# A change to a kernel

A Trainium2 kernel in raw Bass. Each change is traced through the code before it is run; then its result is given, and at the end why.

## The inputs

From the reference program:

~~~python
kernel_name = 'mk_vit_tower_d1_tok_img512_r4_8607b3'
~~~

The reference program's inputs, by name, type and shape:

~~~text
x: float32 [128, 3, 64, 64]
L0_tok_w: float32 [128, 768]
L0_tok_b: float32 [128]
L0_attn_qkv_w: float32 [384, 128]
L0_attn_proj_w: float32 [128, 128]
L0_attn_proj_b: float32 [128]
L0_ffn_router_w: float32 [128, 8]
L0_ffn_router_b: float32 [8]
L0_ffn_Wi: float32 [8, 128, 512]
L0_ffn_Wh: float32 [8, 128, 512]
L0_ffn_b: float32 [8, 512]
L0_ffn_Wo: float32 [8, 128, 128]
L0_ffn_bo: float32 [8, 128]
~~~

## The kernel

This version passes the check below. Parts that the changes do not touch are left out, as marked.

~~~python
from contextlib import ExitStack
import concourse.bass as bass
from concourse import mybir
ALU = mybir.AluOpType
ACT = mybir.ActivationFunctionType
AX_X = mybir.AxisListType.X
F32 = mybir.dt.float32
F16 = mybir.dt.float16
I32 = mybir.dt.int32
P = 128
IMAGES = 128
PATCHES = 16
TOKENS = IMAGES * PATCHES
KCH = 6
DH = 16
EXPERTS, TOPK = 8, 2
GATES = 4 * P
ROW_TILES = 4
SUPER = ROW_TILES * P
NSUPER = TOKENS // SUPER
TILES = NSUPER * ROW_TILES
STREAMS = 2
ROUNDS = NSUPER // STREAMS
# ... lines 24 to 26 left out
LINKS = 72
BIG = 3.0e38
TINY = 2.0 ** -100
W_TOP = 16.0
SUM_SCALE = 2.0 ** -10
EXPONENT = 0x7F800000
# ... lines 33 to 38 stand in the diff
BODIES = IMAGES // UNROLL
C_IDENT = 0
C_BAND = 128
C_OWN = 160
C_RANK = 166
C_COLS = 174
def vit_moe_lstm_kernel(nc, patches, tok_w, tok_b, qkv_w, proj_w, proj_b, router_w, router_b,
                        w_in, w_hid, gate_b, w_out, out_b, consts, out):
    with ExitStack() as ctx:
        def sb(name, shape, dt=F32):
            return ctx.enter_context(nc.sbuf_tensor(name, shape, dt))
        def sem(name):
            return ctx.enter_context(nc.semaphore(name))
# ... lines 52 to 59 stand in the diff
        tokb = sb("tokb", [P, 1])
        qkvw = sb("qkvw", [P, 3, P])
# ... lines 62 to 66 left out
        w16 = sb("w16", [P, EXPERTS, 4, GATES], F16)
        sums = sb("sums", [P, 2, EXPERTS])
# ... lines 69 to 75 stand in the diff
        sizes = {"pt": KCH * SUPER, "hT": SUPER, "h1": SUPER, "xn": SUPER, "xnT": SUPER, "qT": SUPER,
                 "kx": 2 * SUPER, "vt": SUPER, "s_a": SUPER, "s_b": SUPER, "s_e": SUPER, "s_p": SUPER,
                 "axT": 2 * SUPER, "oT": SUPER}
        work = sb("work", [P, sum(sizes.values())])
        B = []
        for flat in (work[:, :], mix[:, :, :].rearrange("p e n -> p (e n)")):
            at, one = 0, {}
# ... lines 83 to 95 left out
        logits = sb("logits", [P, TILES, EXPERTS])
        rt = sb("rt", [P, 8, TILES])
        xm = sb("xm", [P, 2, 2, SEQ], F16)
        h16 = sb("h16", [P, 2, 2, SEQ], F16)
        hc = sb("hc", [P, SEQ])
        base = mix[:, :, :].rearrange("p e n -> p (e n)")[:, sum(sizes.values()):sum(sizes.values()) + EXPERTS * GATES]
        base = base.rearrange("p (e n) -> p e n", e=EXPERTS)
# ... lines 103 to 126 stand in the diff
            heads = quads[z][:, :, 0:256].rearrange("p j (t h q) -> p h j t q", t=ROW_TILES, h=2)
            return ([heads[:, h] for h in range(2)],
# ... lines 129 to 133 left out
        def _(sp):
# ... lines 135 to 148 left out
            sp.dma_start(rb_sb[:, :], router_b.partition_broadcast(P)).then_inc(S["w_small_in"], 16)
            sp.dma_start(w32[:, :, 0, :], w_in.rearrange("e p n -> p e n")).then_inc(S["w_in_in"], 16)
            sp.dma_start(base, w_in[:, BIAS_ROW, :].partition_broadcast(P)).then_inc(S["w_in_in"], 16)
            sp.dma_start(w32[:, :, 1, :], w_hid.rearrange("e p n -> p e n")).then_inc(S["w_hid_in"], 16)
            for z in range(STREAMS):
# ... lines 154 to 160 stand in the diff
                src = scr_m[2 * n:2 * n + 2, :, :].rearrange("s k b -> (s k b)")
                sp.dma_start(mst[:, half, :], src.partition_broadcast(P)).then_inc(pair["m_in"][half], 16)
            def load_weights(n, half):
                src = scr_c[2 * n:2 * n + 2, :, :].rearrange("s k b -> (s k b)")
                sp.dma_start(cst_s[:, half, :], src.partition_broadcast(P)).then_inc(pair["c_in"][half], 16)
            def store_tile(t):
                sp.wait_ge(S["y_ready"], t + 1)
# ... lines 168 to 191 stand in the diff
                        sp.wait_ge(pair["hc_done"][1], s + 2)
                        load_weights(n, half)
# ... lines 194 to 199 left out
        def _(pe):
            def tiles(z, bank):
                return [quads[z][:, bank, t * P:(t + 1) * P] for t in range(ROW_TILES)]
# ... lines 203 to 217 left out
                                  start=c == 0, stop=c == KCH - 1)
                m.then_inc(pair["embedded"][z], 1)
# ... lines 220 to 230 stand in the diff
                    turn_rows(z, 1, [B[z]["hT"][:, t * P:(t + 1) * P] for t in range(ROW_TILES)], "h1_tr")
                warm_up(0, 3, 4)
# ... lines 233 to 243 left out
                for z in range(STREAMS):
# ... lines 245 to 248 left out
                    for t in range(ROW_TILES):
                        for c in range(4):
                            for j in range(4):
                                tok = slice(t * P + 32 * j, t * P + 32 * j + 32)
                                m = pe.matmul(quads[z][32 * j:32 * j + 32, c, t * 64:(t + 1) * 64],
# ... lines 254 to 261 stand in the diff
                if last:
                    warm_up(1, 3, KCH)
# ... lines 264 to 283 left out
                    m.then_inc(pair["proj_ready"][z], 1)
# ... lines 285 to 322 stand in the diff
                    if n == 0:
# ... lines 324 to 330 left out
                if n == 2:
                    m.then_inc(pair["gates_ready"][g], 1)
            def turn(g, s):
                pe.wait_ge(pair["row_ready"][g], s + 1)
# ... lines 335 to 377 stand in the diff
                if s + 2 < IMAGES:
                    from_inputs(0, s + 2, 1 - par, (0,))
# ... lines 380 to 383 left out
        def _(act):
# ... lines 385 to 402 left out
            def weights_high(first, count):
                act.wait_ge(S["scale_ready"], 1)
# ... lines 405 to 418 stand in the diff
                    own_head(z, B[z]["kx"][:, 1, :], quads[z][:, 1, :], 1).then_inc(pair["kx_ready"][z], 1)
                for z in range(STREAMS):
                    act.wait_ge(pair["scores_ready"][z], i + 1)
                    s_all = quads[z][:, :, 0:256].rearrange("p c (r i k) -> p c r i k", i=2, k=PATCHES)
                    for n, dst in enumerate(("s_b", "s_e")):
                        ins = own_head(z, B[z][dst].rearrange("p (c r k) -> p c r k", c=4, k=PATCHES),
                                       s_all[:, :, :, n, :], n + 2)
                    ins.then_inc(pair["split_ready"][z], 1)
                for w in range(2):
# ... lines 428 to 435 stand in the diff
                        ins = own_head(z, B[z]["ax"].rearrange("p (r k) -> p r k", k=32)
                                       [:, :, n * PATCHES:(n + 1) * PATCHES],
                                       B[z]["s_p"].rearrange("p (r k) -> p r k", k=PATCHES), n + 2)
                    ins.then_inc(pair["ax_ready"][z], 1)
                if not last:
                    embedding(1, i + 1)
                for z in range(STREAMS):
# ... lines 443 to 451 stand in the diff
                    act.activation(h2[:, bass.ds((i * STREAMS + z) * ROW_TILES, ROW_TILES), :], B[z]["h1"], ACT.Copy)
                for z in range(STREAMS):
                    copy(z, i, "xn2_tr", B[z]["xnT"], 1, "xn2T_ready")
                    act.wait_ge(pair["xn2T_ready"][z], i + 1)
                    act.activation(xT[:, 0, bass.ds((i * STREAMS + z) * SUPER, SUPER)], B[z]["xnT"], ACT.Copy
# ... lines 457 to 469 stand in the diff
                    act.wait_ge(pair["gates_ready"][g], s + 1)
                act.activation(gt[:, g, gates], gate_bank[g][par][:, gates], ACT.Tanh, scale=unscaled
                               ).then_inc(pair[ready][g], 1)
            def cell_tanh(g, s):
                act.wait_ge(pair["c_ready"][g], s + 1)
                act.activation(thc[:, g, :], gt[:, g, 4 * P:5 * P], ACT.Tanh, scale=0.5
                               ).then_inc(pair["thc_ready"][g], 1)
            def state_high(g, s):
                act.wait_ge(pair["tr_ready"][g], s + 1)
                act.activation(h16[:, s % 2, 0, g * HALF:(g + 1) * HALF], turned[g][:, 0:P], ACT.Copy
                               ).then_inc(pair["h_ready"][g], 1)
            IFG, O = slice(0, 3 * P), slice(3 * P, 4 * P)
            act.wait_ge(S["power_done"], 5)
            act.reg_load(unscaled, unscale.bitcast(I32)[0:1, :])
            for s in range(IMAGES):
                par, end = s % 2, s == IMAGES - 1
                gate_tanh(0, s, par, IFG, "ifg_ready")
                gate_tanh(0, s, par, O, "o_ready")
# ... lines 488 to 490 left out
                gate_tanh(1, s, par, IFG, "ifg_ready")
                if not end:
# ... lines 493 to 498 stand in the diff
            dve.wait_ge(S["w_small_in"], 16 * 6)
            def weights_power():
                dve.wait_ge(S["sums_ready"], 1)
                top, power, inverse = (scl[:, n:n + 1] for n in range(3))
                dve.tensor_reduce(top, sums[:, 1, :], AX_X, ALU.max).then_inc(S["power_done"], 1)
# ... lines 504 to 513 left out
                dve.tensor_scalar(scale, inverse, W_TOP, None, ALU.mult).then_inc(S["scale_ready"], 1)
            def weights_low(first, count):
                for e in range(first, first + count):
                    dve.wait_ge(S["scale_ready"], 1)
                    dve.wait_ge(S["high_ready"], e + 1)
# ... lines 519 to 524 stand in the diff
                    if before[z] is not None:
                        done, per_round, n = before[z]
                        dve.wait_ge(done, i * per_round + n)
                    if after is not None:
                        dve.wait_ge(pair[after][z], i * times[0] + times[1])
                    ins = op(z)
# ... lines 531 to 553 left out
                def stt(out, a, s1, b, op0, op1):
# ... lines 555 to 561 stand in the diff
                            dve.wait_ge(pair["h2_ready"][z], i + 1)
                        else:
                            dve.wait_ge(pair[after][z], i + 1)
                        for t in range(ROW_TILES):
                            count[0] += 1
                            dve.bn_stats(bn[:, z, t, :], rows(z, t)).then_inc(S["dve_done"], 1)
                        before[z] = (S["dve_done"], LINKS, count[0])
# ... lines 569 to 588 stand in the diff
                            dve.wait_ge(pair[copied][z], i + 1)
                        for t in range(ROW_TILES):
                            ins = ts(B[z]["xn"][:, t, :], B[z]["h1"][:, t, :], st[:, z, 0, t:t + 1],
                                     st[:, z, 4, t:t + 1], ALU.subtract, ALU.mult)
                            if t % 2 == 1:
                                ins.then_inc(pair[ready][z], 1)
                        before[z] = (pair[ready][z], 2, 2)
                def keys(a):
                    return a.rearrange("p (r k) -> p r k", k=PATCHES)
                def per_row(z, n):
# ... lines 599 to 612 stand in the diff
                    one(z, lambda z: tt(keys(B[z]["s_b"]), keys(B[z]["s_a"]), band, ALU.add))
# ... lines 614 to 619 left out
                for w in range(2):
# ... lines 621 to 623 left out
                    dst = "s_p" if w == 0 else "s_e"
# ... lines 625 to 627 left out
                            shift(z, 1)
# ... lines 629 to 637 stand in the diff
                    ins.then_inc(pair["oT_ready"][z], 1)
# ... lines 639 to 699 stand in the diff
                                         in0=gt[:, g, 0:2 * P].rearrange("p (a u) -> p a u", u=P), scalar=1.0,
                                         in1=gt[:, g, 2 * P:].rearrange("p (a u) -> p a u", a=2)[:, :, 0:P],
                                         op0=ALU.add, op1=ALU.mult).then_inc(pair["prod_ready"][g], 1)
# ... lines 703 to 707 left out
            def cols(g):
                return slice(g * HALF, (g + 1) * HALF)
# ... lines 710 to 717 left out
            def weighted_state(g, s):
                half, in_half = s // 2 % 2, s % 2
                dve.wait_ge(pair["c_in"][half], (s // 4 + 1) * 16)
                if s == IMAGES - 1:
                    dve.wait_ge(pair["tr_ready"][g], s + 1)
                dve.wait_ge(pair["mixed"][g], s + 1)
# ... lines 724 to 747 stand in the diff
                state_row(0, s)
# ... lines 749 to 760 left out
                    state_low(1, s)
# ... lines 762 to 774 stand in the diff
                pool.memset(h16[:, :, 1, g * HALF:(g + 1) * HALF], 0.0).then_inc(pair["low_ready"][g], 1)
            for par in range(2):
                pool.memset(xm[:, par, 0, :], 2.0).then_inc(S["ones_ready"], 1)
                pool.memset(xm[:, par, 1, :], 0.0).then_inc(S["ones_ready"], 1)
# ... lines 779 to 785 left out
            for e in range(EXPERTS):
                cell_gate = w32[:, e, :, 2 * P:3 * P]
                pool.tensor_scalar(cell_gate, cell_gate, 2.0, None, ALU.mult).then_inc(S["cell_ready"], 1)
            pool.wait_ge(S["w_out_in"], 32)
            pool.tensor_scalar(bo2[:, :], bo2[:, :], 2.0, None, ALU.mult).then_inc(S["ones_ready"], 1)
# ... lines 791 to 796 stand in the diff
                at = s % (2 * UNROLL) * PATCHES
                pool.tensor_tensor(ring[:, 4 * g:4 * g + 4, at:at + PATCHES], by_choice[:, :, 0, :],
                                   by_choice[:, :, 1, :], ALU.add).then_inc(pair["mixed"][g], 1)
# ... lines 800 to 818 left out
    for n, scale in enumerate((DH ** -0.5, 1.0, 0.5)):
# ... lines 820 to 852 left out
~~~

## The check

Each version is built for the chip and then run in the instruction-level simulator with its race detector on. The run must end, and the outputs must be finite and agree with the reference within bounds. A version can fail by a data race, a semaphore race, a deadlock, NaN or inf, wrong values, a read of memory that it has not written, or a refusal by the build. The simulator fills memory that was never written with NaN and refuses most reads of bytes that still belong to an earlier tile.

## Change 1, to the kernel above

~~~diff
--- before.py
+++ after.py
@@ -33,6 +33,9 @@
 TWICE_BIAS = float(254 << 23)
 IN_HI, IN_LO, HID_HI, HID_LO = range(4)
 BIAS_ROW = P - 1
+TABLES = {2: 22, 3: 28}
+ROUTE_EXP = 13
+LATE_BIAS = 8
 SEQ = EXPERTS * TOPK * PATCHES
 HALF = SEQ // 2
 UNROLL = P // PATCHES
@@ -52,8 +55,9 @@
         quads = [ctx.enter_context(nc.psum_tensor(f"quad{z}", [P, 4, 512], F32)) for z in range(2)]
         gate_bank = [[quads[0][:, 2 * g + par, :] for par in range(2)] for g in range(2)]
         turned = [quads[1][:, g, :] for g in range(2)]
+        router_bank = [quads[1][:, 2 + z, 0:ROW_TILES * EXPERTS] for z in range(2)]
         y_bank = [quads[1][:, 2 + n, 0:P] for n in range(2)]
-        bias_bank = [quads[1][:, n, :] for n in range(NSUPER)]
+        bias_bank = [quads[0][:, 3, :], quads[0][:, 0, :]]
         cst = sb("cst", [P, C_COLS])
         ident = cst[:, C_IDENT:C_IDENT + P]
         tokw = sb("tokw", [P, KCH, P])
@@ -69,7 +73,7 @@
         scl = sb("scl", [P, 5])
         scale, unscale = scl[:, 3:4], scl[:, 4:5]
         wo = sb("wo", [P, EXPERTS, P])
-        bo2 = sb("bo2", [2 * EXPERTS, P])
+        bo2 = sb("bo2", [P, P])
         h2 = sb("h2", [P, TILES, P])
         xT = sb("xT", [P, 2, TOKENS], F16)
         mix = sb("mix", [P, EXPERTS, TOKENS])
@@ -103,24 +107,27 @@
         ring = mix[:, :, :].rearrange("p e n -> p (e n)")[:, 0:2 * EXPERTS * P].rearrange("p (e n) -> p e n", e=EXPERTS)
         gt = work[:, 0:12 * P].rearrange("p (g n) -> p g n", g=2)
         prod = work[:, 12 * P:16 * P].rearrange("p (g n) -> p g n", g=2)
-        cst_s = work[:, 16 * P:16 * P + 4 * SEQ].rearrange("p (h n) -> p h n", h=2)
-        h_row = work[:, 25 * P:27 * P].rearrange("p (g n) -> p g n", g=2)
-        thc = work[:, 29 * P:31 * P].rearrange("p (g n) -> p g n", g=2)
-        mst = work[:, 31 * P:35 * P].bitcast(F16).rearrange("p (h n) -> p h n", h=2)
-        ck = work[:, 35 * P:39 * P].rearrange("p (t n) -> p t n", t=TILES)
-        ckT = work[0:2 * SEQ // PATCHES, 39 * P:55 * P]
-        maskT = work[0:2 * SEQ // PATCHES, 55 * P:63 * P].bitcast(F16)
-        lg = work[:, 63 * P:68 * P].rearrange("p (n t e) -> p n t e", n=5, t=TILES)
+        h_row = work[:, 16 * P:18 * P].rearrange("p (g n) -> p g n", g=2)
+        thc = work[:, 18 * P:20 * P].rearrange("p (g n) -> p g n", g=2)
+        bias_sb = work[:, 0:2 * SUPER].rearrange("p (n c) -> p n c", n=2)
+        upper = mix[:, :, :].rearrange("p e n -> p (e n)")[:, sum(sizes.values()):]
+        ck = upper[:, 0:4 * P].rearrange("p (t n) -> p t n", t=TILES)
+        ckT_all = upper[:, 4 * P:20 * P]
+        ckT = ckT_all[0:2 * SEQ // PATCHES, :]
+        maskT = upper[0:2 * SEQ // PATCHES, 20 * P:28 * P].bitcast(F16)
+        mst = upper[:, 28 * P:32 * P].bitcast(F16).rearrange("p (h n) -> p h n", h=2)
+        cst_s = upper[:, 32 * P:32 * P + 4 * SEQ].rearrange("p (h n) -> p h n", h=2)
+        lg = upper[:, 40 * P:40 * P + 3 * TILES // ROUNDS * EXPERTS].rearrange("p (n t e) -> p n t e", n=3, e=EXPERTS)
         scr_c = nc.dram_tensor("scr_c", [IMAGES, 16, PATCHES], F32).ap()
         scr_m = nc.dram_tensor("scr_m", [IMAGES, 16, PATCHES], F16).ap()
         names = """const_in tok_w_in w_small_in w_out_in w_in_in w_hid_in bias_in diff_ready
             cell_ready sum_ready sums_ready power_done scale_ready high_ready w_low ones_ready dve_done routed gap_ready gexp_ready ck_ready zeroed xT_ready
-            xm_ready bias_psum bias_added y_psum y_ready y_out""".split()
+            xm_ready bias_cleared ckT_cleared bias_psum bias_copied bias_added y_psum y_ready y_out""".split()
         S = {n: sem(n) for n in names}
         names = """patches_in patches_first embedded hT_ready h1_tr h1_ready xn_ready xn_tr xnT_ready qkv_ready
             q_copied v_copied kx_ready scores_ready split_ready shifted exp_ready p_ready ax_ready axT_ready
             heads_ready half_ready oT_ready proj_ready h2_ready xn2_ready xn2_tr xn2T_ready xT_hi xT_lo router_ready ck_tr
-            ckT_ready scr_stored m_in c_in gates_ready ifg_ready o_ready prod_ready c_ready tr_ready thc_ready
+            ckT_ready maskT_ready c_stored m_stored m_in c_in gates_ready ifg_ready o_ready prod_ready c_ready tr_ready thc_ready
             row_ready h_ready low_ready hc_done mixed""".split()
         pair = {n: [sem(f"{n}{z}") for z in range(2)] for n in names}
         def head_parts(z):
@@ -154,7 +161,8 @@
                 sp.wait_ge(pair["embedded"][z], 1)
                 load_patches(z, 1)
             sp.dma_start(wo[:, :, :], w_out.rearrange("e p n -> p e n")).then_inc(S["w_out_in"], 16)
-            sp.dma_start(bo2[:, :], out_b).then_inc(S["w_out_in"], 16)
+            sp.wait_ge(S["bias_cleared"], 1)
+            sp.dma_start(bo2[0:2 * EXPERTS, :], out_b).then_inc(S["w_out_in"], 16)
             sp.wait_ge(S["diff_ready"], EXPERTS)
             sp.dma_start(w32[BIAS_ROW:P, :, 0, :], gate_b.unsqueeze(0)).then_inc(S["bias_in"], 16)
             def load_masks(n, half):
@@ -168,24 +176,28 @@
                 sp.dma_start(out_v[:, t:t + 1, :], h2[:, t:t + 1, :]).then_inc(S["y_out"], 16)
             def store_routing(n):
                 z, window = n % STREAMS, slice(n * SUPER, (n + 1) * SUPER)
-                sp.wait_ge(pair["ckT_ready"][z], n // STREAMS + 1)
-                for scr, src in ((scr_m, maskT[16:32, window]), (scr_c, ckT[0:16, window])):
-                    sp.dma_start(scr[bass.ds(n * 32, 32), :, :].rearrange("s k b -> k s b"),
-                                 src.rearrange("k (s b) -> k s b", b=PATCHES)).then_inc(pair["scr_stored"][z], 16)
+                for ready, scr, src, stored in (("ckT_ready", scr_c, ckT[0:16, window], "c_stored"),
+                                                ("maskT_ready", scr_m, maskT[16:32, window], "m_stored")):
+                    sp.wait_ge(pair[ready][z], n // STREAMS + 1)
+                    sp.dma_start(scr[n * 32:(n + 1) * 32, :, :].rearrange("s k b -> k s b"),
+                                 src.rearrange("k (s b) -> k s b", b=PATCHES)).then_inc(pair[stored][z], 16)
             store_routing(0)
             store_routing(1)
-            sp.wait_ge(pair["scr_stored"][0], 32)
+            sp.wait_ge(pair["m_stored"][0], 16)
             for half in range(2):
                 load_masks(half, half)
+            sp.wait_ge(pair["c_stored"][0], 16)
             for half in range(2):
                 load_weights(half, half)
-            store_routing(2)
-            store_routing(3)
-            for z in range(STREAMS):
-                sp.wait_ge(pair["scr_stored"][z], 32 * ROUNDS)
             for t in range(BODIES):
                 for s in range(t * UNROLL, (t + 1) * UNROLL, 2):
                     n, half = s // 2 + 2, s // 2 % 2
+                    if s in (TABLES[2] + 4, TABLES[3] + 4):
+                        store_routing(2 + (s == TABLES[3] + 4))
+                    if n < IMAGES // 2 and n % 16 == 0:
+                        z, stored = n // 16 % STREAMS, n // 16 // STREAMS + 1
+                        sp.wait_ge(pair["c_stored"][z], stored * 16)
+                        sp.wait_ge(pair["m_stored"][z], stored * 16)
                     if n < IMAGES // 2:
                         sp.wait_ge(S["xm_ready"], s + 2)
                         load_masks(n, half)
@@ -220,11 +232,27 @@
             def warm_up(z, bank, times):
                 for _ in range(times):
                     pe.matmul(quads[z][:, bank, :], tokw[:, 0, :], tokw[:, 1:5, :], start=True, stop=True)
+            def turn_routing(n, dst):
+                for t in range(ROW_TILES):
+                    m = pe.transpose(dst[:, t * P:(t + 1) * P], ck[:, n * ROW_TILES + t, :], ident)
+                m.then_inc(pair["ck_tr"][n % STREAMS], 1)
             pe.wait_ge(S["tok_w_in"], 16)
             for z in range(STREAMS):
                 embed(z, 0)
             pe.wait_ge(S["w_small_in"], 16 * 6)
             pe.wait_ge(S["const_in"], 16)
+            def gates(g, par):
+                return gate_bank[g][par]
+            def from_inputs(g, s, par, passes=range(3), alone=False):
+                pe.wait_ge(S["xm_ready"], s + 1)
+                for n in passes:
+                    part, w = ((0, IN_HI), (0, IN_LO), (1, IN_HI))[n]
+                    for q in range(4):
+                        e = 4 * g + q
+                        m = pe.matmul(gates(g, par)[32 * q:32 * q + 32], xm[:, par, part, 32 * e:32 * e + 32],
+                                      w16[:, e, w, :], start=n == 0, stop=alone and n == 2)
+                if alone:
+                    m.then_inc(pair["gates_ready"][g], 1)
             def attention(i, last):
                 for z in range(STREAMS):
                     pe.wait_ge(pair["hT_ready"][z], i + 1)
@@ -254,8 +282,21 @@
                                               qT[32 * c:32 * c + 32, tok], kx[32 * c:32 * c + 32, :, tok],
                                               start=True, stop=True)
                     m.then_inc(pair["scores_ready"][z], 1)
-                if not last:
-                    pe.wait_ge(pair["split_ready"][0], i + 1)
+                pe.wait_ge(pair["split_ready"][0], i + 1)
+                if last:
+                    pe.wait_ge(S["ck_ready"], 1)
+                    for n in range(2):
+                        turn_routing(n, quads[0][0:4 * EXPERTS, 1 + n, :])
+                    pe.wait_ge(S["w_out_in"], 32)
+                    pe.wait_ge(S["ones_ready"], 4 + 1)
+                    for n in range(2):
+                        pe.wait_ge(pair["ckT_ready"][n], 1)
+                        for t in range(n * ROW_TILES, (n + 1) * ROW_TILES):
+                            m = pe.matmul(bias_bank[n][:, t % ROW_TILES * P:(t % ROW_TILES + 1) * P],
+                                          ckT[0:2 * EXPERTS, t * P:(t + 1) * P], bo2[0:2 * EXPERTS, :],
+                                          start=True, stop=True)
+                        m.then_inc(S["bias_psum"], 1)
+                else:
                     embed(0, i + 1)
                 pe.wait_ge(pair["split_ready"][1], i + 1)
                 pe.wait_ge(pair["exp_ready"][0], i * 2 + 2)
@@ -285,38 +326,20 @@
                 warm_up(0, 3, 4)
                 for z in range(STREAMS):
                     turn_normed(z, 1, i, "xn2_ready", "xn2_tr")
+                if last:
+                    pe.wait_ge(S["high_ready"], EXPERTS)
+                    pe.wait_ge(S["w_low"], EXPERTS)
+                    pe.wait_ge(S["ones_ready"], 4 + 1)
+                    for g in range(2):
+                        from_inputs(g, 0, 0, alone=True)
                 for z in range(STREAMS):
                     pe.wait_ge(pair["xn2T_ready"][z], i + 1)
                     for t in range(ROW_TILES):
-                        m = pe.matmul(quads[z][:, 2, t * EXPERTS:(t + 1) * EXPERTS],
+                        m = pe.matmul(router_bank[z][:, t * EXPERTS:(t + 1) * EXPERTS],
                                       B[z]["xnT"][:, t * P:(t + 1) * P], rw_sb[:, :], start=True, stop=True)
                     m.then_inc(pair["router_ready"][z], 1)
             for i in range(ROUNDS):
                 attention(i, i == ROUNDS - 1)
-            pe.wait_ge(S["ck_ready"], 1)
-            for n in range(NSUPER):
-                z, bank = n % STREAMS, 2 + n // STREAMS
-                for t in range(ROW_TILES):
-                    m = pe.transpose(tiles(z, bank)[t][0:4 * EXPERTS, :], ck[:, n * ROW_TILES + t, :], ident)
-                m.then_inc(pair["ck_tr"][z], 1)
-            pe.wait_ge(S["ones_ready"], 4 + 1)
-            for n in range(NSUPER):
-                pe.wait_ge(pair["ckT_ready"][n % STREAMS], n // STREAMS + 1)
-                for t in range(ROW_TILES):
-                    at = (n * ROW_TILES + t) * P
-                    m = pe.matmul(bias_bank[n][:, t * P:(t + 1) * P], ckT[0:2 * EXPERTS, at:at + P], bo2[:, :],
-                                  start=True, stop=True)
-                m.then_inc(S["bias_psum"], 1)
-            def gates(g, par):
-                return gate_bank[g][par]
-            def from_inputs(g, s, par, passes=range(3)):
-                pe.wait_ge(S["xm_ready"], s + 1)
-                for n in passes:
-                    part, w = ((0, IN_HI), (0, IN_LO), (1, IN_HI))[n]
-                    for q in range(4):
-                        e = 4 * g + q
-                        pe.matmul(gates(g, par)[32 * q:32 * q + 32], xm[:, par, part, 32 * e:32 * e + 32],
-                                  w16[:, e, w, :], start=n == 0, stop=False)
             def from_hidden(g, s, par, passes=range(3)):
                 for n in passes:
                     part, w = ((0, HID_HI), (0, HID_LO), (1, HID_HI))[n]
@@ -335,43 +358,42 @@
                 if s > 0:
                     pe.wait_ge(pair["hc_done"][g], s)
                 pe.transpose(turned[g][:, 0:P], h_row[:, g, :], ident).then_inc(pair["tr_ready"][g], 1)
-            pe.wait_ge(S["ones_ready"], 4 + 1)
-            pe.wait_ge(S["high_ready"], EXPERTS)
-            pe.wait_ge(S["w_low"], EXPERTS)
-            pe.wait_ge(S["zeroed"], 1)
-            for g in range(2):
-                pe.wait_ge(pair["mixed"][g], 1)
-            for z in range(STREAMS):
-                pe.wait_ge(pair["ckT_ready"][z], ROUNDS)
+            def output_bias(t):
+                pe.wait_ge(S["y_ready"], t - 1)
+                pe.matmul(y_bank[t % 2], ckT_all[:, t * P:(t + 1) * P], bo2[:, :], start=True, stop=False)
             def output(t, e):
                 half = t % 2
                 if e % 4 == 0:
                     pe.wait_ge(pair["mixed"][e // 4], t * UNROLL + (UNROLL + 1))
-                if e == 0:
-                    if t < 2:
-                        pe.wait_ge(S["bias_added"], NSUPER)
-                    else:
-                        pe.wait_ge(S["y_ready"], t - 1)
+                if e == 0 and 2 <= t < LATE_BIAS:
+                    pe.wait_ge(S["y_ready"], t - 1)
+                    for z in range(STREAMS):
+                        pe.wait_ge(pair["maskT_ready"][z], 1 + (t > 2 + z))
                 m = pe.matmul(y_bank[half], ring[:, e, half * P:(half + 1) * P], wo[:, e, :],
-                              start=e == 0, stop=e == EXPERTS - 1)
+                              start=e == 0 and t < LATE_BIAS, stop=e == EXPERTS - 1)
                 if e == EXPERTS - 1:
                     m.then_inc(S["y_psum"], 1)
-            from_inputs(0, 0, 0, (0,))
-            for s in range(-1, IMAGES):
+            from_inputs(0, 1, 1, (0,))
+            for g in range(2):
+                pe.wait_ge(pair["mixed"][g], 1)
+            for s in range(IMAGES):
                 par = (s + 1) % 2
-                if s == 0:
-                    pe.wait_ge(S["bias_added"], 2)
-                if s >= 0:
-                    turn(0, s)
+                turn(0, s)
                 if s + 1 < IMAGES:
                     from_inputs(0, s + 1, par, (1, 2))
                     from_hidden(0, s + 1, par)
                     from_inputs(1, s + 1, par, (0, 1))
-                if s >= 0:
-                    turn(1, s)
+                turn(1, s)
                 if s > UNROLL:
                     t, e = (s - UNROLL - 1) // UNROLL, (s - UNROLL - 1) % UNROLL
                     output(t, e)
+                if s % UNROLL == 5 and s // UNROLL >= LATE_BIAS:
+                    output_bias(s // UNROLL)
+                for n in (2, 3):
+                    if s == TABLES[n]:
+                        pe.wait_ge(S["ck_ready"], 2)
+                        pe.wait_ge(S["y_ready"], n - 1)
+                        turn_routing(n, quads[1][0:4 * EXPERTS, n, :])
                 if s + 1 < IMAGES:
                     from_inputs(1, s + 1, par, (2,))
                     from_hidden(1, s + 1, par)
@@ -405,14 +427,29 @@
                 for e in range(first, first + count):
                     act.activation(w16[:, e, 0::2, :], w32[:, e, :, :], ACT.Identity, scale=scale
                                    ).then_inc(S["high_ready"], 1)
+            def gap_exp(i):
+                tiles = slice(i * TILES // ROUNDS, (i + 1) * TILES // ROUNDS)
+                act.wait_ge(S["gap_ready"], i + 1)
+                act.activation(rt[:, 7, tiles], rt[:, 6, tiles], ACT.Exp).then_inc(S["gexp_ready"], 1)
+            def copy_weights(n, src):
+                act.wait_ge(S["ckT_cleared"], 1)
+                act.wait_ge(pair["ck_tr"][n % STREAMS], n // STREAMS + 1)
+                act.activation(ckT[:, n * SUPER:(n + 1) * SUPER], src, ACT.Copy
+                               ).then_inc(pair["ckT_ready"][n % STREAMS], 1)
+            def copy_masks(n, src):
+                act.activation(maskT[0:32, n * SUPER:(n + 1) * SUPER], src, ACT.Copy, scale=2.0
+                               ).then_inc(pair["maskT_ready"][n % STREAMS], 1)
             def attention(i, last):
                 for z in range(STREAMS):
                     act.wait_ge(S["dve_done"], i * LINKS + (z + 1) * ROW_TILES)
                     copy(z, i, "h1_tr", B[z]["h1_f"], 1, "h1_ready")
                 if last:
-                    weights_high(0, 6)
+                    weights_high(0, 3)
+                    gap_exp(0)
                 for z in range(STREAMS):
                     copy(z, i, "xn_tr", B[z]["xnT"], 2, "xnT_ready")
+                if last:
+                    weights_high(3, 3)
                 for z in range(STREAMS):
                     act.wait_ge(pair["qkv_ready"][z], i + 1)
                     own_head(z, B[z]["kx"][:, 0, :], quads[z][:, 1, :], 0)
@@ -428,8 +465,17 @@
                     for z in range(STREAMS):
                         act.wait_ge(pair["shifted"][z], i * 2 + (w + 1))
                         act.activation(B[z]["s_e"], B[z]["s_b"], ACT.Exp).then_inc(pair["exp_ready"][z], 1)
+                        if last and w == 0 and z == 0:
+                            for n in range(2):
+                                copy_weights(n, quads[0][0:4 * EXPERTS, 1 + n, :])
+                                copy_masks(n, quads[0][0:4 * EXPERTS, 1 + n, :])
                     if w == 0 and not last:
                         embedding(0, i + 1)
+                    if w == 0 and last:
+                        weights_high(6, 2)
+                        for n in range(2):
+                            act.wait_ge(S["bias_psum"], n + 1)
+                            act.activation(bias_sb[:, n, :], bias_bank[n], ACT.Copy).then_inc(S["bias_copied"], 1)
                 for z in range(STREAMS):
                     act.wait_ge(pair["p_ready"][z], i + 1)
                     for n in range(2):
@@ -443,9 +489,7 @@
                     heads, own = head_parts(z)
                     act.wait_ge(pair["heads_ready"][z], i + 1)
                     own_head(z, own, heads[0], 4).then_inc(pair["half_ready"][z], 1)
-                if last:
-                    weights_high(6, 2)
-                else:
+                if not last:
                     weights_sum()
                 for z in range(STREAMS):
                     act.wait_ge(pair["h2_ready"][z], i + 1)
@@ -457,13 +501,6 @@
                                    ).then_inc(pair["xT_hi"][z], 1)
             for i in range(ROUNDS):
                 attention(i, i == ROUNDS - 1)
-            act.wait_ge(S["gap_ready"], 1)
-            act.activation(rt[:, 7, :], rt[:, 6, :], ACT.Exp).then_inc(S["gexp_ready"], 1)
-            for n in range(NSUPER):
-                z, bank, window = n % STREAMS, 2 + n // STREAMS, slice(n * SUPER, (n + 1) * SUPER)
-                act.wait_ge(pair["ck_tr"][z], n // STREAMS + 1)
-                act.activation(maskT[0:32, window], quads[z][0:32, bank, :], ACT.Copy, scale=2.0)
-                act.activation(ckT[:, window], quads[z][0:32, bank, :], ACT.Copy).then_inc(pair["ckT_ready"][z], 1)
             unscaled = act.alloc_register("unscaled")
             def gate_tanh(g, s, par, gates, ready):
                 if ready == "ifg_ready":
@@ -493,6 +530,13 @@
                     state_high(0, s)
                 gate_tanh(1, s, par, O, "o_ready")
                 cell_tanh(1, s)
+                if s == ROUTE_EXP:
+                    gap_exp(1)
+                for n in (2, 3):
+                    if s == TABLES[n] + 1:
+                        copy_weights(n, quads[1][0:4 * EXPERTS, n, :])
+                    if s == TABLES[n] + 2:
+                        copy_masks(n, quads[1][0:4 * EXPERTS, n, :])
         @block.vector
         def _(dve):
             dve.wait_ge(S["const_in"], 16)
@@ -519,6 +563,74 @@
                     dve.scalar_tensor_tensor(out=w16[:, e, 1::2, :], in0=w32[:, e, :, :], scalar=scale,
                                              in1=w16[:, e, 0::2, :], op0=ALU.mult, op1=ALU.subtract
                                              ).then_inc(S["w_low"], 1)
+            def masked_input(s):
+                par, half, in_half = s % 2, s // 2 % 2, s % 2
+                dve.wait_ge(pair["m_in"][half], (s // 4 + 1) * 16)
+                x_s = xT[0:BIAS_ROW, :, s * PATCHES:(s + 1) * PATCHES].unsqueeze(2).to_broadcast(
+                    [BIAS_ROW, 2, 16, PATCHES])
+                m_s = mst[0:BIAS_ROW, half, in_half * SEQ:(in_half + 1) * SEQ].unsqueeze(1).to_broadcast(
+                    [BIAS_ROW, 2, SEQ])
+                dve.tensor_tensor(xm[0:BIAS_ROW, par, :, :].rearrange("p a (k b) -> p a k b", b=PATCHES), x_s,
+                                  m_s.rearrange("p a (k b) -> p a k b", b=PATCHES), ALU.mult
+                                  ).then_inc(S["xm_ready"], 1)
+            linked = [0]
+            def link(ins):
+                linked[0] += 1
+                ins.then_inc(S["routed"], 1)
+            def linked_done():
+                dve.wait_ge(S["routed"], linked[0])
+            def routing(i):
+                SCORE, REST, EQUAL = range(3)
+                tiles = slice(i * TILES // ROUNDS, (i + 1) * TILES // ROUNDS)
+                shape = [P, TILES // ROUNDS, EXPERTS]
+                rank = cst[:, C_RANK:C_RANK + EXPERTS].unsqueeze(1).to_broadcast(shape)
+                def cols(n):
+                    return rt[:, n, tiles].unsqueeze(2).to_broadcast(shape)
+                def choice(k, rows):
+                    return ck[:, tiles, rows:rows + 16].rearrange("p t (e k) -> p t e k", k=2)[:, :, :, k]
+                dve.wait_ge(S["dve_done"], (i + 1) * LINKS)
+                dve.wait_ge(S["diff_ready"], EXPERTS)
+                for n, src in enumerate((logits[:, tiles, :], lg[:, REST])):
+                    linked_done()
+                    link(dve.tensor_reduce(rt[:, n, tiles], src, AX_X, ALU.max))
+                    yield
+                    linked_done()
+                    link(dve.tensor_tensor(lg[:, EQUAL], src, cols(n), ALU.is_equal))
+                    yield
+                    linked_done()
+                    link(dve.tensor_tensor(lg[:, SCORE], lg[:, EQUAL], rank, ALU.mult))
+                    yield
+                    linked_done()
+                    link(dve.tensor_reduce(rt[:, 2, tiles], lg[:, SCORE], AX_X, ALU.max))
+                    yield
+                    linked_done()
+                    link(dve.tensor_tensor(choice(n, 16), lg[:, SCORE], cols(2), ALU.is_equal))
+                    yield
+                    if n == 0:
+                        linked_done()
+                        link(dve.scalar_tensor_tensor(out=lg[:, REST], in0=choice(0, 16), scalar=-BIG,
+                                                      in1=logits[:, tiles, :], op0=ALU.mult, op1=ALU.add))
+                        yield
+                dve.tensor_tensor(rt[:, 6, tiles], rt[:, 1, tiles], rt[:, 0, tiles], ALU.subtract
+                                  ).then_inc(S["gap_ready"], 1)
+                yield
+                dve.wait_ge(S["gexp_ready"], i + 1)
+                link(dve.tensor_scalar(rt[:, 3, tiles], rt[:, 7, tiles], 1.0, None, ALU.add))
+                yield
+                linked_done()
+                link(dve.reciprocal(rt[:, 4, tiles], rt[:, 3, tiles]))
+                yield
+                linked_done()
+                link(dve.tensor_tensor(rt[:, 5, tiles], rt[:, 7, tiles], rt[:, 4, tiles], ALU.mult))
+                yield
+                linked_done()
+                link(dve.scalar_tensor_tensor(out=choice(0, 0), in0=choice(0, 16), scalar=0.5, in1=cols(4),
+                                              op0=ALU.mult, op1=ALU.mult))
+                yield
+                dve.scalar_tensor_tensor(out=choice(1, 0), in0=choice(1, 16), scalar=0.5, in1=cols(5),
+                                         op0=ALU.mult, op1=ALU.mult).then_inc(S["ck_ready"], 1)
+                yield
+            first, second = routing(0), routing(1)
             def attention(i, last):
                 count, before = [0], [None, None]
                 def one(z, op, after=None, times=(1, 1), ready=None):
@@ -555,7 +667,7 @@
                     return dve.scalar_tensor_tensor(out=out, in0=a, scalar=s1, in1=b, op0=op0, op1=op1)
                 def small(z, n, width=ROW_TILES):
                     return st[:, z, n, 0:width]
-                def layernorm(rows, after, ready, src_op=None, copied=None):
+                def layernorm(rows, after, ready, src_op=None, copied=None, beside=iter(())):
                     for z in range(STREAMS):
                         if src_op is not None:
                             one(z, src_op, after, ready="h2_ready")
@@ -569,20 +681,32 @@
                     even, odd, m2 = bn[:, :, :, 1], bn[:, :, :, 4], (bn[:, :, :, 2], bn[:, :, :, 5])
                     total, delta, var, y, t = (st[:, :, n, 0:ROW_TILES] for n in (0, 1, 3, 4, 5))
                     joint(lambda: tt(delta, even, odd, ALU.subtract))
+                    next(beside, None)
                     joint(lambda: tt(var, *m2, ALU.add), False)
                     joint(lambda: tt(total, even, odd, ALU.add), False)
                     joint(lambda: stt(delta, delta, 0.25 * P, delta, ALU.mult, ALU.mult))
+                    next(beside, None)
                     joint(lambda: ts(total, total, 0.5, None, ALU.mult), False)
                     joint(lambda: stt(var, delta, P * LN_EPS, var, ALU.add, ALU.add))
+                    next(beside, None)
                     joint(lambda: ts(sti[:, :, :], var.bitcast(I32), 1, None, ALU.logical_shift_right))
+                    next(beside, None)
                     joint(lambda: ts(y.bitcast(I32), sti[:, :, :], -1.0, RSQRT_GUESS, ALU.mult, ALU.add))
+                    next(beside, None)
                     joint(lambda: stt(t, y, -0.5 * RSTD_SCALE, y, ALU.mult, ALU.mult))
+                    next(beside, None)
                     joint(lambda: tt(t, t, var, ALU.mult))
+                    next(beside, None)
                     joint(lambda: stt(y, t, 1.5 * RSTD_SCALE, y, ALU.add, ALU.mult))
+                    next(beside, None)
                     joint(lambda: stt(t, y, RSTD_SCALE ** -2, y, ALU.mult, ALU.mult))
+                    next(beside, None)
                     joint(lambda: tt(t, t, var, ALU.mult))
+                    next(beside, None)
                     joint(lambda: stt(t, t, -10.0 / 3.0, t, ALU.add, ALU.mult))
+                    next(beside, None)
                     joint(lambda: stt(y, t, 5.0, y, ALU.add, ALU.mult))
+                    next(beside, None)
                     dve.wait_ge(S["dve_done"], i * LINKS + count[0])
                     for z in range(STREAMS):
                         if copied is not None:
@@ -599,14 +723,20 @@
                     return small(z, n, 32).unsqueeze(2).to_broadcast([P, 32, PATCHES])
                 def own_col(n):
                     return cst[:, C_OWN + n:C_OWN + n + 1]
-                layernorm(lambda z, t: quads[z][:, 1, t * P:(t + 1) * P], "h1_tr", "xn_ready", copied="h1_ready")
+                layernorm(lambda z, t: quads[z][:, 1, t * P:(t + 1) * P], "h1_tr", "xn_ready", copied="h1_ready",
+                          beside=first if last else iter(()))
                 both(lambda z: tt(B[z]["h1"], B[z]["h1"], projb[:, :].unsqueeze(1).to_broadcast([P, ROW_TILES, P]),
                                   ALU.add))
                 if last:
-                    weights_low(0, 3)
+                    for e in range(4):
+                        weights_low(e, 1)
+                        next(first)
                 for z in range(STREAMS):
                     one(z, lambda z: dve.tensor_copy(B[z]["qT"], quads[z][:, 0, :]), "qkv_ready", ready="q_copied")
                     one(z, lambda z: dve.tensor_copy(B[z]["vt_f"], quads[z][:, 3, :]), ready="v_copied")
+                    if last:
+                        weights_low(4 + z, 1)
+                        next(first, None)
                 def shift(z, w):
                     band = cst[:, C_BAND + w * PATCHES:C_BAND + (w + 1) * PATCHES] \
                         .unsqueeze(1).to_broadcast([P, 32, PATCHES])
@@ -629,9 +759,11 @@
                 both(lambda z: tt(B[z]["s_p"], B[z]["s_p"], B[z]["s_e"], ALU.add), ready="p_ready")
                 both(lambda z: dve.transpose(B[z]["axT"], B[z]["ax"]), "ax_ready", ready="axT_ready")
                 if last:
-                    weights_low(3, 1)
+                    weights_low(6, 1)
                 for z in range(STREAMS):
                     heads, own = head_parts(z)
+                    if last and z == 1:
+                        weights_low(7, 1)
                     dve.wait_ge(pair["half_ready"][z], i + 1)
                     for j in range(4):
                         ins = stt(own[:, j], heads[1][:, j], own_col(5), own[:, j], ALU.mult, ALU.add)
@@ -639,61 +771,24 @@
                     before[z] = (pair["oT_ready"][z], 1, 1)
                 layernorm(lambda z, t: B[z]["h1"][:, t, :], "proj_ready", "xn2_ready",
                           lambda z: tt(B[z]["h1_f"], B[z]["h1_f"], quads[z][:, 0, :], ALU.add))
-                if not last:
+                if last:
+                    dve.wait_ge(S["ones_ready"], 4)
+                    masked_input(0)
+                    masked_input(1)
+                else:
                     weights_power()
                 for_all = lambda z: slice((i * STREAMS + z) * SUPER, (i * STREAMS + z + 1) * SUPER)
                 both(lambda z: tt(xT[:, 1, for_all(z)], B[z]["xnT"], xT[:, 0, for_all(z)], ALU.subtract), "xT_hi",
                      ready="xT_lo")
                 both(lambda z: tt(logits[:, bass.ds((i * STREAMS + z) * ROW_TILES, ROW_TILES)],
-                                  quads[z][:, 2, 0:32].rearrange("p (t e) -> p t e", e=EXPERTS),
+                                  router_bank[z].rearrange("p (t e) -> p t e", e=EXPERTS),
                                   rb_sb[:, :].unsqueeze(1).to_broadcast([P, ROW_TILES, EXPERTS]), ALU.add),
                      "router_ready")
                 assert last or count[0] == LINKS, count[0]
-            SCORE, FIRST, SECOND, REST, EQUAL = range(5)
             for i in range(ROUNDS):
                 attention(i, i == ROUNDS - 1)
-            chained = [0]
-            def chain(ins):
-                chained[0] += 1
-                ins.then_inc(S["routed"], 1)
-                dve.wait_ge(S["routed"], chained[0])
-            def cols(n):
-                return rt[:, n, :].unsqueeze(2).to_broadcast([P, TILES, EXPERTS])
-            rank = cst[:, C_RANK:C_RANK + EXPERTS].unsqueeze(1).to_broadcast([P, TILES, EXPERTS])
-            dve.wait_ge(S["dve_done"], ROUNDS * LINKS)
-            for n, (src, hot) in enumerate(((logits[:, :, :], FIRST), (lg[:, REST], SECOND))):
-                chain(dve.tensor_reduce(rt[:, n, :], src, AX_X, ALU.max))
-                chain(dve.tensor_tensor(lg[:, EQUAL], src, cols(n), ALU.is_equal))
-                chain(dve.tensor_tensor(lg[:, SCORE], lg[:, EQUAL], rank, ALU.mult))
-                chain(dve.tensor_reduce(rt[:, 2, :], lg[:, SCORE], AX_X, ALU.max))
-                chain(dve.tensor_tensor(lg[:, hot], lg[:, SCORE], cols(2), ALU.is_equal))
-                if n == 0:
-                    chain(dve.scalar_tensor_tensor(out=lg[:, REST], in0=lg[:, FIRST], scalar=-BIG,
-                                                   in1=logits[:, :, :], op0=ALU.mult, op1=ALU.add))
-            dve.tensor_tensor(rt[:, 6, :], rt[:, 1, :], rt[:, 0, :], ALU.subtract).then_inc(S["gap_ready"], 1)
-            def choice(k, rows):
-                return ck[:, :, rows:rows + 16].rearrange("p t (e k) -> p t e k", k=2)[:, :, :, k]
-            for k, hot in enumerate((FIRST, SECOND)):
-                chain(dve.tensor_copy(choice(k, 16), lg[:, hot]))
-            dve.wait_ge(S["gexp_ready"], 1)
-            chain(dve.tensor_scalar(rt[:, 3, :], rt[:, 7, :], 1.0, None, ALU.add))
-            chain(dve.reciprocal(rt[:, 4, :], rt[:, 3, :]))
-            chain(dve.tensor_tensor(rt[:, 5, :], rt[:, 7, :], rt[:, 4, :], ALU.mult))
-            for k, hot in enumerate((FIRST, SECOND)):
-                chain(dve.scalar_tensor_tensor(out=choice(k, 0), in0=lg[:, hot], scalar=0.5, in1=cols(4 + k),
-                                               op0=ALU.mult, op1=ALU.mult))
-            dve.sem_inc(S["ck_ready"])
-            weights_low(4, 4)
-            for z in range(STREAMS):
-                dve.wait_ge(pair["xT_lo"][z], ROUNDS)
-            dve.memset(gt[:, :, 4 * P:], 0.0).then_inc(S["zeroed"], 1)
             dve.wait_ge(S["zeroed"], 1)
-            def add_biases(n):
-                dve.wait_ge(S["bias_psum"], n + 1)
-                rows = h2[:, n * ROW_TILES:(n + 1) * ROW_TILES, :].rearrange("p t c -> p (t c)")
-                dve.tensor_tensor(rows, bias_bank[n], rows, ALU.add).then_inc(S["bias_added"], 1)
-            for n in range(2):
-                add_biases(n)
+            dve.wait_ge(S["bias_added"], 2)
             def products(g, s):
                 dve.wait_ge(pair["ifg_ready"][g], s + 1)
                 dve.scalar_tensor_tensor(out=prod[:, g, :].rearrange("p (a u) -> p a u", u=P),
@@ -724,24 +819,10 @@
                 dve.tensor_tensor(hc[:, cols(g)], turned[g][:, 0:P],
                                   cst_s[:, half, in_half * SEQ + g * HALF:in_half * SEQ + (g + 1) * HALF],
                                   ALU.mult).then_inc(pair["hc_done"][g], 1)
-            def masked_input(s):
-                par, half, in_half = s % 2, s // 2 % 2, s % 2
-                dve.wait_ge(pair["m_in"][half], (s // 4 + 1) * 16)
-                x_s = xT[0:BIAS_ROW, :, s * PATCHES:(s + 1) * PATCHES].unsqueeze(2).to_broadcast(
-                    [BIAS_ROW, 2, 16, PATCHES])
-                m_s = mst[0:BIAS_ROW, half, in_half * SEQ:(in_half + 1) * SEQ].unsqueeze(1).to_broadcast(
-                    [BIAS_ROW, 2, SEQ])
-                dve.tensor_tensor(xm[0:BIAS_ROW, par, :, :].rearrange("p a (k b) -> p a k b", b=PATCHES), x_s,
-                                  m_s.rearrange("p a (k b) -> p a k b", b=PATCHES), ALU.mult
-                                  ).then_inc(S["xm_ready"], 1)
-            dve.wait_ge(S["ones_ready"], 4)
-            masked_input(0)
-            masked_input(1)
             products(0, 0)
             cell(0, 0)
             def add_output(t):
                 dve.wait_ge(S["y_psum"], t + 1)
-                dve.wait_ge(S["bias_added"], NSUPER)
                 dve.tensor_tensor(h2[:, t, :], y_bank[t % 2], h2[:, t, :], ALU.add).then_inc(S["y_ready"], 1)
             for s in range(IMAGES):
                 end = s == IMAGES - 1
@@ -762,13 +843,14 @@
                 weighted_state(0, s)
                 if s % UNROLL == 0 and s >= 2 * UNROLL:
                     add_output(s // UNROLL - 2)
-                if s in (1, 2):
-                    add_biases(s + 1)
+                if 1 <= s < ROUTE_EXP or s >= ROUTE_EXP + 2:
+                    next(second, None)
             weighted_state(1, IMAGES - 1)
             for t in range(BODIES - 2, BODIES):
                 add_output(t)
         @block.gpsimd
         def _(pool):
+            pool.memset(bo2[:, :], 0.0).then_inc(S["bias_cleared"], 1)
             for g in range(2):
                 pool.memset(hc[:, g * HALF:(g + 1) * HALF], 0.0).then_inc(pair["mixed"][g], 1)
                 pool.memset(h16[:, :, 0, g * HALF:(g + 1) * HALF], 0.0).then_inc(pair["h_ready"][g], 1)
@@ -791,6 +873,13 @@
             pool.wait_ge(S["sum_ready"], EXPERTS)
             pool.partition_all_reduce(sums[:, 1, :], sums[:, 0, :], P, bass.bass_isa.ReduceOp.max
                                       ).then_inc(S["sums_ready"], 1)
+            pool.memset(ckT_all, 0.0).then_inc(S["ckT_cleared"], 1)
+            for n in range(2):
+                pool.wait_ge(S["bias_copied"], n + 1)
+                rows = h2[:, n * ROW_TILES:(n + 1) * ROW_TILES, :].rearrange("p t c -> p (t c)")
+                pool.tensor_tensor(rows, rows, bias_sb[:, n, :], ALU.add).then_inc(S["bias_added"], 1)
+            pool.wait_ge(S["bias_added"], 2)
+            pool.memset(gt[:, :, 4 * P:], 0.0).then_inc(S["zeroed"], 1)
             def mixed_state(g, s):
                 pool.wait_ge(pair["hc_done"][g], s + 1)
                 by_choice = hc[:, g * HALF:(g + 1) * HALF].rearrange("p (e k b) -> p e k b", k=2, b=PATCHES)
~~~

### Trace

1. Hunks in diff order.
- Constants `TABLES`, `ROUTE_EXP`, `LATE_BIAS`.
- `router_bank` (quads[1] banks 2, 3) and `bias_bank` (quads[0] banks 3, 0) are defined; `bo2` grows to 128 partitions.
- `bias_sb`, `h_row` and `thc` are laid in `work`; `ck`, `ckT_all`, `maskT`, `mst`, `cst_s`, `lg` move into `upper` of `mix`. New semaphores are added.
- SP: the `bo2` load waits for a clear; stores are split into `c_stored` and `m_stored`; routing tables 2 and 3 are stored inside the step loop.
- PE: the routing transposes and bias matmuls of tables 0 and 1 and the first gates move into the last attention round; `output_bias` is new.
- ACT: `gap_exp`, `copy_weights` and `copy_masks` move; the bias copies are new.
- DVE: routing becomes two generators; `masked_input` moves; `add_biases` goes.
- Pool: memsets of `bo2` and `ckT_all`, bias additions, and the `gt` zeroing.

2. Layout. With SUPER = 512, the sizes sum to 6*512 + 15*512 = 10752 = 84P, and `mix` has 128P, so `upper` has 44P. `ck` takes 0:4P, `ckT_all` 4P:20P, `maskT` 20P:28P, `mst` 28P:32P, `cst_s` 32P:40P (SEQ = 256), and `lg` 40P plus 192 columns. All fit and are disjoint. `base` covers upper 0:32P. DVE waits `diff_ready` before writing `ck`; SP waits it before loading `mst`; ACT follows through `ck_ready`. The lines that make `diff_ready` are left out, but its name and SP's use fit the end of the `base` reads.

3. Generator count. `routing` yields 6 + 5 times, then once for the gap, then 5 times: 17. The layernorm has 12 `next(beside, None)`, the `weights_low` loop adds 4, and the z = 0 trip adds the 17th, which increments `ck_ready`. Step 13 waits `gexp_ready` 1. ACT issues `gap_exp(0)` after `weights_high(0, 3)`, which covers `weights_low(0)`; there is no cycle. `weights_low(4)` and `(5)` need high_ready 5 and 6, given by `weights_high(3, 3)`; e = 6 and 7 follow `weights_high(6, 2)` before `ax_ready`. All eight run once.

4. Could the last step read `choice(1, 16)` or `cols(5)` too early? Steps 14 and 16 call `linked_done()` after those writes, so they are finished.

5. PSUM in the last round. Transposes write quads[0] banks 1 and 2 after `split_ready[0]`. ACT reads them after `ck_tr`; bias matmuls write banks 3 and 0; ACT copies those after `bias_psum`. The heads come after `ax_ready`, a later ACT instruction. The Trainium skill's TensorE page calls ACT's queue strict FIFO, so the reads precede it. `from_inputs(g, 0, 0, alone=True)` then uses banks 0 and 2 after `xn2_ready`, behind DVE's read of the projection in bank 0.

6. Step loop. UNROLL = 8. The second generator is called at s = 1..12 (the gap at 12); ACT's exponential comes at 13; calls 13 to 17 come at s = 15..19, so `ck_ready` reaches 2. PE at s = 22 waits y_ready 1, given by `add_output(0)` at s = 16. At s = 28 it waits y_ready 2, from s = 24. ACT copies at 23, 24 and at 29, 30. SP stores at s = 26 and 32, before n = 32 (s = 60) and n = 48 (s = 92). There is no deadlock.

7. Does `output(2, 0)` at s = 25 overwrite bank 2 while ACT copies its masks? The wait `1 + (t > 2 + z)` gives only 1 for t = 2, z = 0. However, `turn(0, 25)` comes first and needs `row_ready[0]` 26. The row needs that step's gates, whose tanh ACT issues after its s = 24 copies. The later reader closes this one.

8. `output_bias(8)` at s = 69 needs y_ready 7, set at s = 64. Its ckT columns were copied at s = 23, and PE saw `maskT_ready` 2 at t = 3 and t = 4. `start=e == 0 and t < LATE_BIAS` is then false for t = 8, so the output accumulates on the bias. Rows 16 to 127 of `bo2` are zero, and those of `ckT_all` from 32 are zero too. The last call, t = 15 at s = 125, needs 14, set at s = 120.

9. The removed block held `dve.wait_ge(pair["xT_lo"][z], ROUNDS)`. The following logits operation goes through `one`, whose `before[z]` wait appears to cover it; the lines that set `before` there are left out.

10. `bias_sb` is `work[:, 0:2 * SUPER]`, columns 0 to 1023. `gt` is `work[:, 0:12 * P]`, so `gt[:, 0, 0:3P]` is columns 0 to 383, inside `bias_sb[:, 0, :]`. Pool reads that in `pool.tensor_tensor(rows, rows, bias_sb[:, n, :], ALU.add).then_inc(S["bias_added"], 1)`. Who holds ACT's first write of `gt` until that read is over?

11. ACT's first write is `gate_tanh(0, 0, 0, IFG, "ifg_ready")`. Its waits are `act.wait_ge(S["power_done"], 5)` and `gates_ready[0]` at 1. PE raises the latter in `from_inputs(0, 0, 0, alone=True)`, behind `high_ready`, `w_low`, `ones_ready` 5 and `xm_ready` 1. The first four come from ACT, DVE's weights, earlier Pool memsets and DVE's `masked_input(0)`. That last waits `m_in`, hence SP's store of `maskT`, and no Pool addition.

12. Is there another path? The `bias_added` waits are on Pool itself and on DVE, `dve.wait_ge(S["bias_added"], 2)`; `zeroed` is also waited by DVE. Both DVE waits stand after the attention loop, after `masked_input(0)`. PE's old waits on `zeroed` and `bias_added` are deleted. PE's `mixed` wait at 1 is met by the early memset of `hc`. ACT's remaining attention waits (among them `xn2_tr` and `h2_ready`) lead back to PE and DVE work before those two waits. So ACT's tanh of group 0 is unordered against Pool's read of `bias_sb[:, 0, :]`. The O gate, columns 384 to 511, is likewise unordered.

13. Group 1 is different: DVE's `products(0, 0)` follows its `bias_added` wait, and ACT's path to group 1 lies behind `cell_tanh` on the printed structure, though that call's position is in left-out lines. Pool's `gt` memset is at columns from 4P, which the group 0 tanh does not touch; it is self-ordered by Pool's own wait.

14. In time the Pool additions probably end long before, since PV, projection and a layernorm lie between, so values are likely right. The fault is a write after read with no semaphore path, present on every schedule as a missing order. No deadlock, illegal operand or wrong count was found. The forecast is a data race on `work` columns 0 to 511 between Pool and ACT; a pass would need a detector that judges only by actual overlap.

Verdict before the run: it fails with a data race (chance of passing: 30 in 100).

### Result

The version failed with a data race.

~~~text
RaceCondition: Single-core race (core 0)
WRITE(work) without proper synchronization with prior op READ(work) which is Pool instruction #38, but this WRITE is only synchronized with Pool instructions through #36.
Prior Instruction I-14865 :  PL TensorTensor wait:S[bias_copied]>=1 out=[dt.float32@h2_set:[[2048, 128], [1, 512]]] in=[dt.float32@h2_set:[[2048, 128], [1, 512]], dt.float32@work_set:[[10752, 128], [1, 512]]] op=AluOpType.add  update:S[bias_added]++1
Current Instruction I-9409 : ACT Activation wait:S[gates_ready0]>=1 out=[dt.float32@work_set:[[10752, 128], [1, 384]]] in=[dt.float32@quad0_set:[[2048, 128], [1, 384]], 0, R[Activation_unscaled], 0] func=ActivationFunctionType.Tanh  update:S[ifg_ready0]++1
~~~

## Trying a fix

Steps 10 to 12 found this: Pool #38 is the n = 0 addition reading `bias_sb` columns 0 to 511, I-9409 ACT's IFG tanh writing 384. ACT must wait for `bias_added` 2 itself, which also covers `bias_sb[:, 1, :]` beneath group 1; waiting on PE would stall matmuls.

~~~diff
--- before.py
+++ after.py
@@ -517,4 +517,5 @@
                                ).then_inc(pair["h_ready"][g], 1)
             IFG, O = slice(0, 3 * P), slice(3 * P, 4 * P)
+            act.wait_ge(S["bias_added"], 2)
             act.wait_ge(S["power_done"], 5)
             act.reg_load(unscaled, unscale.bitcast(I32)[0:1, :])
~~~

Both Pool reads of `bias_sb` end before `bias_added` reaches 2, and every write of `gt` by ACT now follows that. Pool's additions need only `bias_copied`, raised earlier on ACT, so no cycle arises, and nothing raises the count past 2. The risk left is a second fault hidden by the first, in the step loop's reuse of the `y_bank` banks for routing or in the moved weight and mask stores. Chance of passing: 82 in 100.

The patched version passed the check.

The run confirms that with ACT's wait on `bias_added` no race is reported; the patched version was not run on a chip. The patch cures the fault, giving up only overlap between ACT's first gates and Pool's additions. ACT need not wait "itself": the same wait on PE before `from_inputs(g, 0, 0, alone=True)` would order them; that it "would stall matmuls" was not tested. "need only `bias_copied`" is false: Pool's queue first passes `pool.wait_ge(S["sum_ready"], EXPERTS)`.

## Why change 1 failed

The deciding rule comes from the message: a write must be ordered after an earlier read of the same bytes. Before the change `bias_sb` did not exist. DVE read the biases from PSUM, and PE waited for `zeroed` before its gates.

The Trainium skill's architecture page calls unsynchronised access to the same memory a real hazard. On a chip the Pool addition could add tanh values into `h2`. Whether timing would ever allow that is not run.

The trace in hindsight. Steps 10 to 12 decided it and hold in their conclusion. One detail in step 11 is false: it credits `ones_ready` 5 to "earlier Pool memsets". Four increments are the `xm` memsets; the printed fifth is `pool.tensor_scalar(bo2[:, :], bo2[:, :], 2.0, None, ALU.mult)`. The conclusion stands, since that instruction also precedes the additions. Steps 2, 9 and 13 lean on left-out lines (the end of the `base` reads, `before`, the place of `cell_tanh`). The O gate that step 12 adds likely shared the fault, on columns 384 to 511; the patched version's wait precedes it too. Step 14's timing remark is a guess.

To carry over. When a change gives a scratch buffer bytes that another view of the same tensor writes later, or removes a wait on the way to that write, trace the waits of the engine that writes back to every read of those bytes; a wait on a third engine helps only if the write depends on it.
